# Residual add of the first layer's turnover stage moved from the vector engine to GpSimd, with the layer-norm statistics staggered one group behind

A Trainium2 kernel in raw Bass, reviewed for correctness before it was run.

## The reference

~~~python
import numpy as np
import jax
import jax.numpy as jnp
def _softmax(x, axis=-1):
    return jax.nn.softmax(x, axis=axis)
def _gelu(x):
    return jax.nn.gelu(x, approximate=True)
def _silu(x):
    return jax.nn.silu(x)
def _sigmoid(x):
    return jax.nn.sigmoid(x)
def _layernorm(x, axis=-1, eps=1e-05):
    m = jnp.mean(x, axis=axis, keepdims=True)
    v = jnp.var(x, axis=axis, keepdims=True)
    return (x - m) / jnp.sqrt(v + eps)
def _scatter_add(tgt, idx, src, axis=0):
    return tgt.at[idx].add(src)
def _segment_sum(src, seg, n):
    return jax.ops.segment_sum(src, seg, n)
kernel_name = 'mk_recurrent_d2_jaxref_r4_5d888d'
def setup_inputs(seed: int=0):
    np.random.seed(seed)
    _w = jnp.asarray
    def _L0_attn_setup():
        import jax, jax.numpy as jnp
        import numpy as np
        DT_MIN, DT_MAX, STAB_EPS, RMS_EPS = (0.0001, 10.0, 1e-08, 1e-06)
        def soft_clamp(x, mn=DT_MIN, mx=DT_MAX):
            center = (mx + mn) / 2.0
            half = (mx - mn) / 2.0
            return center + half * jnp.tanh((x - center) / half)
        key = jax.random.key(seed)
        ks = jax.random.split(key, 8)
        B, L, D, N = (1, 1024, 256, 16)
        s = D ** (-0.5)
        x = jax.random.normal(ks[0], (B, L, D), jnp.float32)
        A_log = jnp.broadcast_to(jnp.log(jnp.arange(1, N + 1, dtype=jnp.float32)), (D, N))
        W_delta = jax.random.normal(ks[1], (D, D), jnp.float32) * s
        b_delta = jax.random.normal(ks[2], (D,), jnp.float32) * 0.1
        W_B = jax.random.normal(ks[3], (D, N), jnp.float32) * s
        W_C = jax.random.normal(ks[4], (D, N), jnp.float32) * s
        D_skip = jax.random.normal(ks[5], (D,), jnp.float32) * 0.1 + 1.0
        norm_weight = jnp.ones((D,), jnp.float32)
        return {'x': x, 'A_log': A_log, 'W_delta': W_delta, 'b_delta': b_delta, 'W_B': W_B, 'W_C': W_C, 'D_skip': D_skip, 'norm_weight': norm_weight}
    _L0_attn_in = _L0_attn_setup()
    def _L0_ffn_setup():
        import jax, jax.numpy as jnp
        import numpy as np
        D_MODEL = 256
        EXPERT_DIM = 128
        N_EXPERTS = 8
        TOP_K = 2
        def _sq_relu(h):
            return jnp.square(jax.nn.relu(h))
        key = jax.random.key(seed)
        ks = jax.random.split(key, 6)
        s = 0.02
        x = jax.random.normal(ks[0], (2, 512, D_MODEL), dtype=jnp.float32)
        Ws1 = jax.random.normal(ks[1], (D_MODEL, EXPERT_DIM), dtype=jnp.float32) * s
        Ws2 = jax.random.normal(ks[2], (EXPERT_DIM, D_MODEL), dtype=jnp.float32) * s
        W1 = jax.random.normal(ks[3], (N_EXPERTS, D_MODEL, EXPERT_DIM), dtype=jnp.float32) * s
        W2 = jax.random.normal(ks[4], (N_EXPERTS, EXPERT_DIM, D_MODEL), dtype=jnp.float32) * s
        Wr = jax.random.normal(ks[5], (D_MODEL, N_EXPERTS), dtype=jnp.float32) * s
        return {'x': x, 'Ws1': Ws1, 'Ws2': Ws2, 'W1': W1, 'W2': W2, 'Wr': Wr}
    _L0_ffn_in = _L0_ffn_setup()
    def _L1_attn_setup():
        import jax, jax.numpy as jnp
        import numpy as np
        EMBED_DIM = 256
        NUM_HEADS = 16
        EFF_HEADS = NUM_HEADS // 2
        HEAD_DIM = EMBED_DIM // NUM_HEADS
        LAMBDA_INIT = 0.8
        B, N = (2, 512)
        key = jax.random.key(seed)
        ks = jax.random.split(key, 14)
        s = 0.02
        return {'x': jax.random.normal(ks[0], (B, N, EMBED_DIM), dtype=jnp.float32), 'Wq': jax.random.normal(ks[1], (EMBED_DIM, EMBED_DIM), dtype=jnp.float32) * s, 'bq': jnp.zeros((EMBED_DIM,), dtype=jnp.float32), 'Wk': jax.random.normal(ks[2], (EMBED_DIM, EMBED_DIM), dtype=jnp.float32) * s, 'bk': jnp.zeros((EMBED_DIM,), dtype=jnp.float32), 'Wv': jax.random.normal(ks[3], (EMBED_DIM, EMBED_DIM), dtype=jnp.float32) * s, 'bv': jnp.zeros((EMBED_DIM,), dtype=jnp.float32), 'Wp': jax.random.normal(ks[4], (EMBED_DIM, EMBED_DIM), dtype=jnp.float32) * s, 'bp': jnp.zeros((EMBED_DIM,), dtype=jnp.float32), 'lambda_q1': jax.random.normal(ks[5], (EFF_HEADS, 1, HEAD_DIM), dtype=jnp.float32) * s, 'lambda_k1': jax.random.normal(ks[6], (EFF_HEADS, 1, HEAD_DIM), dtype=jnp.float32) * s, 'lambda_q2': jax.random.normal(ks[7], (EFF_HEADS, 1, HEAD_DIM), dtype=jnp.float32) * s, 'lambda_k2': jax.random.normal(ks[8], (EFF_HEADS, 1, HEAD_DIM), dtype=jnp.float32) * s}
    _L1_attn_in = _L1_attn_setup()
    def _L1_ffn_setup():
        import jax, jax.numpy as jnp
        import numpy as np
        B, C, D = (2, 512, 256)
        I = 512
        E, K = (8, 2)
        CF = 1.25
        key = jax.random.key(seed)
        k1, k2, k3, k4 = jax.random.split(key, 4)
        scale = 0.02
        return {'hidden_states': jax.random.normal(k1, (B, C, D), jnp.float32), 'Wg': jax.random.normal(k2, (E, D), jnp.float32) * scale, 'W1': jax.random.normal(k3, (E, D, 2 * I), jnp.float32) * scale, 'W2': jax.random.normal(k4, (E, I, D), jnp.float32) * scale}
    _L1_ffn_in = _L1_ffn_setup()
    _d = {'L0_attn_x': _L0_attn_in['x'], 'L0_attn_A_log': _L0_attn_in['A_log'], 'L0_attn_W_delta': _L0_attn_in['W_delta'], 'L0_attn_b_delta': _L0_attn_in['b_delta'], 'L0_attn_W_B': _L0_attn_in['W_B'], 'L0_attn_W_C': _L0_attn_in['W_C'], 'L0_attn_D_skip': _L0_attn_in['D_skip'], 'L0_attn_norm_weight': _L0_attn_in['norm_weight'], 'L0_ffn_Ws1': _L0_ffn_in['Ws1'], 'L0_ffn_Ws2': _L0_ffn_in['Ws2'], 'L0_ffn_W1': _L0_ffn_in['W1'], 'L0_ffn_W2': _L0_ffn_in['W2'], 'L0_ffn_Wr': _L0_ffn_in['Wr'], 'L1_attn_Wq': _L1_attn_in['Wq'], 'L1_attn_bq': _L1_attn_in['bq'], 'L1_attn_Wk': _L1_attn_in['Wk'], 'L1_attn_bk': _L1_attn_in['bk'], 'L1_attn_Wv': _L1_attn_in['Wv'], 'L1_attn_bv': _L1_attn_in['bv'], 'L1_attn_Wp': _L1_attn_in['Wp'], 'L1_attn_bp': _L1_attn_in['bp'], 'L1_attn_lambda_q1': _L1_attn_in['lambda_q1'], 'L1_attn_lambda_k1': _L1_attn_in['lambda_k1'], 'L1_attn_lambda_q2': _L1_attn_in['lambda_q2'], 'L1_attn_lambda_k2': _L1_attn_in['lambda_k2'], 'L1_ffn_Wg': _L1_ffn_in['Wg'], 'L1_ffn_W1': _L1_ffn_in['W1'], 'L1_ffn_W2': _L1_ffn_in['W2']}
    _x0 = _d['L0_attn_x']
    _d['L0_attn_x'] = jax.random.normal(jax.random.fold_in(jax.random.key(seed), 1), (4, 2048, 256), dtype=_x0.dtype)
    del _x0
    return _d
def reference(L0_attn_x, L0_attn_A_log, L0_attn_W_delta, L0_attn_b_delta, L0_attn_W_B, L0_attn_W_C, L0_attn_D_skip, L0_attn_norm_weight, L0_ffn_Ws1, L0_ffn_Ws2, L0_ffn_W1, L0_ffn_W2, L0_ffn_Wr, L1_attn_Wq, L1_attn_bq, L1_attn_Wk, L1_attn_bk, L1_attn_Wv, L1_attn_bv, L1_attn_Wp, L1_attn_bp, L1_attn_lambda_q1, L1_attn_lambda_k1, L1_attn_lambda_q2, L1_attn_lambda_k2, L1_ffn_Wg, L1_ffn_W1, L1_ffn_W2):
    def _L0_attn_ref(x, A_log, W_delta, b_delta, W_B, W_C, D_skip, norm_weight):
        import jax, jax.numpy as jnp
        import numpy as np
        DT_MIN, DT_MAX, STAB_EPS, RMS_EPS = (0.0001, 10.0, 1e-08, 1e-06)
        def soft_clamp(x, mn=DT_MIN, mx=DT_MAX):
            center = (mx + mn) / 2.0
            half = (mx - mn) / 2.0
            return center + half * jnp.tanh((x - center) / half)
        rms = jnp.sqrt(jnp.mean(x * x, axis=-1, keepdims=True) + RMS_EPS)
        xn = norm_weight * x / rms
        delta = soft_clamp(jax.nn.softplus(xn @ W_delta + b_delta))
        Bp = xn @ W_B
        C = xn @ W_C
        A = -jnp.exp(A_log)
        half_dA = 0.5 * delta[..., None] * A
        denom_inv = 1.0 / jnp.maximum(1.0 - half_dA, STAB_EPS)
        A_bar = (1.0 + half_dA) * denom_inv
        B_bar = jnp.sqrt(delta)[..., None] * Bp[:, :, None, :] * denom_inv
        Bx = B_bar * xn[..., None]
        def step(h, inp):
            a_t, bx_t, c_t = inp
            h = a_t * h + bx_t
            y_t = jnp.einsum('bdn,bn->bd', h, c_t)
            return (h, y_t)
        h0 = jnp.zeros((x.shape[0], A.shape[0], A.shape[1]), x.dtype)
        seq = (jnp.moveaxis(A_bar, 1, 0), jnp.moveaxis(Bx, 1, 0), jnp.moveaxis(C, 1, 0))
        _, ys = jax.lax.scan(step, h0, seq)
        y = jnp.moveaxis(ys, 0, 1) + D_skip * xn
        return y
    def _L0_ffn_ref(x, Ws1, Ws2, W1, W2, Wr):
        import jax, jax.numpy as jnp
        import numpy as np
        D_MODEL = 256
        EXPERT_DIM = 128
        N_EXPERTS = 8
        TOP_K = 2
        def _sq_relu(h):
            return jnp.square(jax.nn.relu(h))
        shape = x.shape
        xf = x.reshape(-1, D_MODEL)
        out_shared = _sq_relu(xf @ Ws1) @ Ws2
        logits = xf @ Wr
        top_vals, top_idx = jax.lax.top_k(logits, TOP_K)
        rw = jax.nn.softmax(top_vals.astype(jnp.float32), axis=-1).astype(x.dtype)
        onehot = jax.nn.one_hot(top_idx, N_EXPERTS, dtype=x.dtype)
        prob = jnp.einsum('tk,tke->te', rw, onehot)
        prob = jnp.trunc(prob)
        h = _sq_relu(jnp.einsum('td,edf->tef', xf, W1))
        y = jnp.einsum('tef,efd->ted', h, W2)
        out_routed = jnp.einsum('ted,te->td', y, prob)
        return (out_shared + out_routed).reshape(shape)
    def _L1_attn_ref(x, Wq, bq, Wk, bk, Wv, bv, Wp, bp, lambda_q1, lambda_k1, lambda_q2, lambda_k2):
        import jax, jax.numpy as jnp
        import numpy as np
        EMBED_DIM = 256
        NUM_HEADS = 16
        EFF_HEADS = NUM_HEADS // 2
        HEAD_DIM = EMBED_DIM // NUM_HEADS
        LAMBDA_INIT = 0.8
        B, N = (2, 512)
        Bb, Nn, C = x.shape
        H, H2, hd = (NUM_HEADS, EFF_HEADS, HEAD_DIM)
        scale = hd ** (-0.5)
        q = (x @ Wq.T + bq).reshape(Bb, Nn, H, hd).transpose(0, 2, 1, 3)
        k = (x @ Wk.T + bk).reshape(Bb, Nn, H, hd).transpose(0, 2, 1, 3)
        v = (x @ Wv.T + bv).reshape(Bb, Nn, H, hd).transpose(0, 2, 1, 3)
        q1, q2 = (q[:, :H2], q[:, H2:])
        k1, k2 = (k[:, :H2], k[:, H2:])
        v1, v2 = (v[:, :H2], v[:, H2:])
        l1 = jnp.exp(jnp.minimum((lambda_q1 * lambda_k1).sum((-1, -2)), 5.0))
        l2 = jnp.exp(jnp.minimum((lambda_q2 * lambda_k2).sum((-1, -2)), 5.0))
        lv = (l1 - l2 + LAMBDA_INIT).mean()
        a1 = jax.nn.softmax(jnp.einsum('bhnd,bhmd->bhnm', q1, k1) * scale, axis=-1)
        x1 = jnp.einsum('bhnm,bhmd->bhnd', a1, v1).transpose(0, 2, 1, 3).reshape(Bb, Nn, C // 2)
        a2 = jax.nn.softmax(jnp.einsum('bhnd,bhmd->bhnm', q2, k2) * scale, axis=-1)
        x2 = jnp.einsum('bhnm,bhmd->bhnd', a2, v2).transpose(0, 2, 1, 3).reshape(Bb, Nn, C // 2)
        out = jnp.concatenate([x1 - lv * x2, x2], axis=-1) @ Wp.T + bp
        return out
    def _L1_ffn_ref(hidden_states, Wg, W1, W2):
        import jax, jax.numpy as jnp
        import numpy as np
        B, C, D = (2, 512, 256)
        I = 512
        E, K = (8, 2)
        CF = 1.25
        Bx, Cx, d = hidden_states.shape
        N = Bx * Cx
        cap = int(N * K * CF / E)
        x = hidden_states.reshape(N, d)
        logits = x @ Wg.T
        top_v, top_i = jax.lax.top_k(logits, K)
        gates = jax.nn.softmax(top_v, axis=-1)
        flat_e = top_i.reshape(N * K)
        gates_f = gates.reshape(N * K)
        tok = jnp.repeat(jnp.arange(N), K)
        onehot = jax.nn.one_hot(flat_e, E, dtype=jnp.int32)
        pos = jnp.cumsum(onehot, axis=0) - 1
        pos_f = jnp.take_along_axis(pos, flat_e[:, None], axis=1)[:, 0]
        keep = pos_f < cap
        pos_safe = jnp.where(keep, pos_f, cap)
        exp_batches = jnp.zeros((E, cap, d), x.dtype).at[flat_e, pos_safe].set(x[tok], mode='drop')
        h = jnp.einsum('ecd,edf->ecf', exp_batches, W1)
        inp, gate = jnp.split(h, 2, axis=-1)
        h = jax.nn.gelu(inp, approximate=False) * gate
        exp_out = jnp.einsum('eci,eid->ecd', h, W2)
        gathered = exp_out[flat_e, jnp.minimum(pos_safe, cap - 1)]
        contrib = jnp.where(keep, gates_f, 0.0)[:, None] * gathered
        out = jax.ops.segment_sum(contrib, tok, num_segments=N)
        return out.reshape(Bx, Cx, d)
    x = L0_attn_x
    xn = _layernorm(x, axis=-1)
    s = _L0_attn_ref(xn, L0_attn_A_log, L0_attn_W_delta, L0_attn_b_delta, L0_attn_W_B, L0_attn_W_C, L0_attn_D_skip, L0_attn_norm_weight)
    g = _silu(_L0_ffn_ref(xn, L0_ffn_Ws1, L0_ffn_Ws2, L0_ffn_W1, L0_ffn_W2, L0_ffn_Wr))
    x = x + s * g
    xn = _layernorm(x, axis=-1)
    s = _L1_attn_ref(xn, L1_attn_Wq, L1_attn_bq, L1_attn_Wk, L1_attn_bk, L1_attn_Wv, L1_attn_bv, L1_attn_Wp, L1_attn_bp, L1_attn_lambda_q1, L1_attn_lambda_k1, L1_attn_lambda_q2, L1_attn_lambda_k2)
    g = _silu(_L1_ffn_ref(xn, L1_ffn_Wg, L1_ffn_W1, L1_ffn_W2))
    x = x + s * g
    return x
_drawn_inputs = setup_inputs
def setup_inputs(seed=0):
    import zlib
    import numpy as np
    out = dict(_drawn_inputs(seed))
    spreads = {'L0_attn_norm_weight': (1.0, 0.6),
     'L1_attn_bq': (0.0, 0.8),
     'L1_attn_bk': (0.0, 2.0),
     'L1_attn_bv': (0.0, 0.8),
     'L1_attn_bp': (0.0, 0.8)}
    factors = {'L0_attn_A_log': 4.697,
     'L0_attn_W_delta': 8.0,
     'L0_attn_b_delta': 8.0,
     'L0_attn_W_B': 2.945,
     'L0_attn_W_C': 2.91,
     'L0_attn_D_skip': 8.0,
     'L1_attn_Wq': 8.0,
     'L1_attn_Wk': 8.0,
     'L1_attn_Wv': 8.0,
     'L1_attn_Wp': 8.0,
     'L1_attn_lambda_q1': 21.831,
     'L1_attn_lambda_k1': 8.0,
     'L1_attn_lambda_q2': 8.0,
     'L1_attn_lambda_k2': 64.0,
     'L1_ffn_Wg': 8.0,
     'L1_ffn_W1': 8.0,
     'L1_ffn_W2': 8.0}
    for name, (base, spread) in spreads.items():
        noise = np.random.default_rng([zlib.crc32(name.encode()), seed]).standard_normal(out[name].shape)
        drawn = base * np.exp(spread * noise) if base else spread * noise
        out[name] = jnp.asarray(drawn.astype(out[name].dtype))
    for name, factor in factors.items():
        out[name] = (out[name] * factor).astype(out[name].dtype)
    return out
~~~

## The kernel before

This version passed the check below.

Parts that the change does not touch are left out, as marked.

~~~python
import numpy as np
import concourse.bass as bass
from concourse import mybir
from contextlib import ExitStack
from collections import namedtuple
F32 = mybir.dt.float32
BF16 = mybir.dt.bfloat16
F16 = mybir.dt.float16
I32 = mybir.dt.int32
U32 = mybir.dt.uint32
ALU = mybir.AluOpType
ACT = mybir.ActivationFunctionType
AX_X = mybir.AxisListType.X
P = 128
B, L, D = 4, 2048, 256
NS = 16
T = B * L
KD = D // P
TILES = L // P
HALF = L // 2
BANK = 512
DT_MIN, DT_MAX, RMS_EPS, LN_EPS = 0.0001, 10.0, 1e-06, 1e-05
CENTER, HALFSPAN = (DT_MAX + DT_MIN) / 2.0, (DT_MAX - DT_MIN) / 2.0
# ... lines 24 to 26 left out
CAP = int(T * 2 * 1.25 / E1)
SLOTS = E1 * CAP
ROWS = 512
PER = CAP // ROWS
BLOCKS = E1 * PER
WIDE1, WIDE2 = KD * 2 * I1, (I1 // P) * D
X_EXP = 10
FAR = float(1 << 20)
H1, HD = 16, 16
SCALE = HD ** -0.5
PART_EXP, ROW_EXP = 13, 15
VW = D + E1
def named(**parts):
    return namedtuple("Parts", parts)(**parts)
def stage_sems(nc, ctx, stage, names):
    found = {n: ctx.enter_context(nc.semaphore(f"{stage}_{n}")) for n in names.split()}
# ... lines 43 to 51 left out
QBUFS = 4
def turnover(nc, done, nxt, io, m):
    with ExitStack() as ctx:
        s = stage_sems(nc, ctx, f"turn{0 if nxt is None else nxt + 1}",
                       "pstats pmv proot prstd pms prr x0 xr turned_r ev_r z zb t_abs t_exp t_ln sp th delta lnd sq u "
                       "bc bcx p1 r1 p2 r2 turned_x ev_x "
                       "sig silu turned_y g x1 stats mv root rstd xn stored turned_n ev_n "
                       "v v_out v_st0 v_st1 top idx lg chain counts base_ok gates gated kept "
                       "logit lgt stop diff ex s1 s2 prob pmax count flag hid relu sqr out acc "
# ... lines 61 to 63 left out
        xp = tiled(flat3(m.x0T))
        x0 = m.nat
        sig = tiled(m.work[:, 0:4096])
        t1 = m.work[:, 0:4096].rearrange("p (k t) -> p k t", k=KD)
        xr = tiled(m.work[:, 4096:8192])
# ... lines 69 to 80 left out
        POS_DONE = 14
        first = done is None
        with nc.Block() as block:
            @block.sync
            def _(sp):
                if first:
                    return
                x1 = io.x1[done:done + 1, :, :].rearrange("o (i p) d -> p (o i) d", p=P)
                for g in range(2):
                    rows = bass.ts(g, 8)
                    sp.wait_ge(s.x1, 8 * (g + 1))
                    sp.dma_start(x1[:, rows, :], m.x[:, rows, :]).then_inc(s.stored, 16)
                for g in range(4):
                    sp.wait_ge(s.v_out, 4 * (g + 1))
# ... lines 95 to 256 left out
                    counts()
                    shared()
                    projections(0, 16)
                if nxt is not None:
                    pe.wait_ge(s.pmax, 1)
                    pe.matmul(m.bank[4][0:1, 0:1], m.pmax, m.ones[:, 0:1], start=True, stop=True).then_inc(s.count, 1)
            @block.vector
            def _(dve):
                n_chain = [0]
                def then(ins):
                    n_chain[0] += 1
                    ins.then_inc(s.chain, 1)
                    dve.wait_ge(s.chain, n_chain[0])
                def prep_stats():
                    if not first:
                        for i in range(TILES):
                            dve.bn_stats(m.stats[:, i, :], xp[:, i, :]).then_inc(s.pstats, 1)
                        for i in range(TILES):
                            dve.wait_ge(s.pstats, i + 1)
                            dve.bn_aggr(pm[:, i, :], m.stats[:, i, :]).then_inc(s.pmv, 1)
                    dve.wait_ge(s.proot, 1)
                    dve.reciprocal(psm[:, 1, :], psm[:, 0, :]).then_inc(s.prstd, 1)
                    dve.wait_ge(s.prstd, 1)
                    dve.tensor_tensor(psm[:, 2, :], psm[:, 1, :], psm[:, 1, :], ALU.mult).then_inc(s.pms, 1)
                    dve.wait_ge(s.pms, 1)
                    if not first:
                        dve.wait_ge(s.pmv, TILES)
                    dve.tensor_tensor(psm[:, 3, :], psm[:, 2, :], pm[:, :, 1], ALU.mult).then_inc(s.pms, 1)
                def prep_norm():
                    for i in range(TILES):
                        if not first:
                            dve.wait_ge(s.silu, i // 4 + 1)
                        dve.tensor_scalar(x0[:, i, :], xp[:, i, :], pm[:, i, 0:1], psm[:, 1, i:i + 1],
                                          ALU.subtract, ALU.mult).then_inc(s.x0, 1)
                        if i == 1:
                            dve.wait_ge(s.proot, 2)
                            dve.reciprocal(psm[:, 5, :], psm[:, 4, :]).then_inc(s.prr, 1)
                def sums(g):
                    if g == 0 and nxt is not None:
                        dve.wait_ge(s.pmv, TILES)
                    dve.wait_ge(s.silu, g + 1)
                    for i in range(4 * g, 4 * g + 4):
                        dve.wait_ge(s.turned_y, i // 2 * 2 + 2)
                        dve.tensor_tensor(sig[:, i, :], sig[:, i, :], m.bank[i // 2 % 4][:, (i % 2) * D:(i % 2 + 1) * D], ALU.mult).then_inc(s.g, 1)
                    for i in range(4 * g, 4 * g + 4):
                        dve.wait_ge(s.g, i + 1)
                        dve.tensor_tensor(m.x[:, i, :], m.x[:, i, :], sig[:, i, :], ALU.add).then_inc(s.x1, 1)
                    for i in range(4 * g, 4 * g + 4):
                        dve.wait_ge(s.x1, i + 1)
                        dve.bn_stats(m.stats[:, i, :], m.x[:, i, :]).then_inc(s.stats, 1)
                    for i in range(4 * g, 4 * g + 4):
                        dve.wait_ge(s.stats, i + 1)
                        dve.bn_aggr(mv[:, i, :], m.stats[:, i, :]).then_inc(s.mv, 1)
                def norm():
                    dve.wait_ge(s.root, 1)
                    dve.reciprocal(sm[:, 1, :], sm[:, 0, :]).then_inc(s.rstd, 1)
                    dve.wait_ge(s.rstd, 1)
                    dve.wait_ge(s.mv, TILES)
                    if nxt is not None:
                        dve.wait_ge(s.turned_r, 8)
                    for i in range(TILES):
                        dve.tensor_scalar(xn[:, i, :], m.x[:, i, :], mv[:, i, 0:1], sm[:, 1, i:i + 1],
                                          ALU.subtract, ALU.mult).then_inc(s.xn, 1)
                def soft_abs():
                    if not first:
                        dve.wait_ge(s.x1, TILES)
                    for k in range(KD):
                        dve.wait_ge(s.zb, 4 * (k + 1))
                        dve.scalar_tensor_tensor(t1[:, k, :], m.lnd[:, k, :], -1.0, m.lnd[:, k, :], ALU.mult, ALU.max).then_inc(s.t_abs, 1)
                def soft_plus():
                    for k in range(KD):
                        dve.wait_ge(s.t_ln, k + 1)
                        dve.scalar_tensor_tensor(m.lnd[:, k, :], m.lnd[:, k, :], 0.0, t1[:, k, :], ALU.max, ALU.add).then_inc(s.sp, 1)
                def split_high():
                    dve.wait_ge(s.p1, 1)
                    dve.tensor_tensor(r1, bcx, m.bc3[:], ALU.subtract).then_inc(s.r1, 1)
                def split_low():
                    dve.wait_ge(s.r1, 1)
                    dve.tensor_copy(m.bc3[32:64, :], r1[32:64, :]).then_inc(s.r2, 1)
                    dve.wait_ge(s.p2, 1)
                    dve.tensor_tensor(m.bc3[64:96, :], r1[64:96, :], p2[64:96, :], ALU.subtract).then_inc(s.r2, 1)
                def clamp():
                    for k in range(KD):
                        dve.wait_ge(s.th, k + 1)
                        dve.tensor_scalar(m.lnd[:, k, :], m.lnd[:, k, :], HALFSPAN, CENTER, ALU.mult, ALU.add).then_inc(s.delta, 1)
                def inputs():
                    for k in range(KD):
                        dve.wait_ge(s.sq, k + 1)
                        dve.tensor_tensor(m.u[:, k, :], t1[:, k, :], m.xrT[:, k, :], ALU.mult).then_inc(s.u, 1)
                def values_out():
                    dve.wait_ge(s.stored, 32)
                    dve.wait_ge(s.xn, TILES)
                    for i in range(TILES):
# ... lines 350 to 353 left out
                        dve.wait_ge(s.v, i + 1)
                        dve.tensor_tensor(vs[:, q % 2, i % 4, :], m.bank[i % 4][:, 0:VW], m.bvg, ALU.add).then_inc(s.v_out, 1)
                        if i % 4 == 3:
                            for r in range(i - 3, i + 1):
# ... lines 358 to 362 left out
                def choose():
# ... lines 364 to 367 left out
                    for k in range(2):
                        then(dve.tensor_tensor(oh[:, k, :, :], m.eid.unsqueeze(1).to_broadcast([P, TILES, E1]),
                                               fidx[:, k, :].unsqueeze(2).to_broadcast([P, TILES, E1]), ALU.is_equal))
                    then(dve.tensor_tensor(oh[:, 2, :, :], oh[:, 0, :, :], oh[:, 1, :, :], ALU.add))
                    then(dve.tensor_copy(base[:, :, 0:1], base[:, :, TILES:TILES + 1]))
                def place_rows():
                    dve.wait_ge(s.counts, 1)
                    then(dve.tensor_copy(m.count.rearrange("p e i -> p i e"), m.bank[1][:, 0:TILES * E1].rearrange("p (i e) -> p i e", e=E1)))
                    for e in range(E1):
                        dve.tensor_tensor_scan(base[:, e, 1:TILES + 1], m.ones[:, 0:TILES], m.count[:, e, :], base[:, e, 0:1],
                                               ALU.mult, ALU.add).then_inc(s.chain, 1)
                    n_chain[0] += E1
                    dve.wait_ge(s.chain, n_chain[0])
                    then(dve.tensor_tensor(pos, base[:, :, 0:TILES].rearrange("p e i -> p i e"),
                                           m.bank[0][:, 0:TILES * E1].rearrange("p (i e) -> p i e", e=E1), ALU.add))
                    assert n_chain[0] == POS_DONE
                    for k in range(2):
                        place, keep, slot, near = (tmp[:, 4 * k + q, :] for q in range(4))
                        then(dve.tensor_tensor(oh[:, k, :, :], oh[:, k, :, :], pos, ALU.mult))
                        then(dve.tensor_reduce(place, oh[:, k, :, :], AX_X, ALU.add))
                        then(dve.tensor_scalar(keep, place, float(CAP), None, ALU.is_lt))
                        then(dve.scalar_tensor_tensor(slot, fidx[:, k, :], float(CAP), place, ALU.mult, ALU.add))
                        then(dve.scalar_tensor_tensor(slot, keep, -FAR, slot, ALU.mult, ALU.add))
                        then(dve.tensor_scalar(m.sidx[:, k, :], slot, FAR, None, ALU.add))
                        dve.sem_inc(s.base_ok, 1)
                        then(dve.tensor_scalar(near, place, float(CAP - 1), None, ALU.min))
                        then(dve.scalar_tensor_tensor(near, fidx[:, k, :], float(CAP), near, ALU.mult, ALU.add))
                        then(dve.tensor_copy(m.gidx[:, k, :], near))
                        then(dve.tensor_tensor(m.dgate[:, k, :], top[:, :, k], top[:, :, 1 - k], ALU.subtract))
# ... lines 397 to 410 left out
                def shared_prob():
                    dve.wait_ge(s.ex, 1)
                    dve.tensor_scalar(t[:, 2, :], t[:, 1, :], 1.0, None, ALU.add).then_inc(s.s1, 1)
                    dve.wait_ge(s.s1, 1)
                    dve.tensor_scalar(t[:, 3, :], t[:, 2, :], 1.0, None, ALU.is_equal).then_inc(s.s2, 1)
# ... lines 416 to 421 left out
                def shared_out():
                    dve.wait_ge(s.turned_x, 8)
                    for i in range(TILES):
                        dve.wait_ge(s.out, i + 1)
                        dve.tensor_copy(m.nat[:, i, :], m.bank[5 + i % 3][:, 0:D]).then_inc(s.acc, 1)
                def split_projections(lo, hi):
                    for n in range(lo, hi):
                        w, k = n // 8, n // 4 % 2
                        dve.wait_ge(s.q1, n + 1)
                        dve.scalar_tensor_tensor(parts[1][:, n % QBUFS, :], m.bank[(n + 2) % 4], (m.bq, m.bk)[w][:, k:k + 1], parts[0][:, n % QBUFS, :],
                                                 ALU.add, ALU.subtract).then_inc(s.q2, 1)
                def bound_projections():
                    flat = lambda w: w.rearrange("p c n -> p (c n)")
                    for w, weight in enumerate((m.wq, m.wk)):
                        dve.tensor_tensor(m.wsq[:, w, :], flat(weight), flat(weight), ALU.mult).then_inc(s.squares, 1)
                    then(dve.tensor_tensor(m.bqk, m.bqk, m.bqk, ALU.mult))
                    then(dve.tensor_reduce(m.qkn[:, 2:4], m.bqk, AX_X, ALU.max))
                    dve.wait_ge(s.colsum, 1)
                    then(dve.tensor_reduce(m.qkn[:, 0:2], m.bank[0].rearrange("p (w n) -> p w n", w=2), AX_X, ALU.max))
                    then(dve.tensor_scalar(m.qkn[:, 0:4], m.qkn[:, 0:4], 1e-30, None, ALU.max))
                    dve.sem_inc(s.bound, 1)
                def scale_projections():
                    bits = lambda ap: ap.bitcast(I32)
                    size, power, factor = m.qkn[:, 4:6], m.qkn[:, 6:8], m.qkn[:, 8:10]
                    dve.wait_ge(s.broot, 1)
                    then(dve.scalar_tensor_tensor(size, m.qkn[:, 0:2], float(D) ** 0.5, m.qkn[:, 2:4], ALU.mult, ALU.add))
                    then(dve.tensor_scalar(bits(power), bits(size), 0x7F800000, None, ALU.bitwise_and))
                    then(dve.tensor_scalar(bits(factor), bits(power), -1.0, float((2 * 127 + PART_EXP - 1) << 23), ALU.mult, ALU.add))
                    then(dve.tensor_tensor(size[:, 0:1], power[:, 0:1], power[:, 1:2], ALU.mult))
                    dve.tensor_scalar(io.score_scale, size[:, 0:1], SCALE * 2.0 ** (-2 * (PART_EXP - 1)), None, ALU.mult).then_inc(s.scaled, 1)
                    for w, pair in enumerate(((m.wq, m.bq), (m.wk, m.bk))):
                        for x in pair:
                            dve.tensor_scalar(x, x, factor[:, w:w + 1], None, ALU.mult).then_inc(s.scaled, 1)
                if first:
                    prep_stats()
                    prep_norm()
                    bound_projections()
                    soft_abs()
                    split_high()
                    scale_projections()
                    soft_plus()
                    shared_top()
                    clamp()
                    split_low()
                    shared_out()
                    inputs()
                    shared_prob()
                elif nxt is None:
                    for g in range(4):
                        sums(g)
                    norm()
                    values_out()
                    choose()
                    place_rows()
                    gate_rows()
                    split_projections(0, 16)
                else:
                    prep_stats()
                    prep_norm()
                    for g in range(4):
                        sums(g)
                    norm()
                    soft_abs()
                    split_high()
                    values_out()
                    choose()
                    split_low()
                    place_rows()
                    soft_plus()
                    clamp()
                    shared_top()
                    shared_out()
                    inputs()
                    shared_prob()
                    gate_rows()
                    split_projections(0, 16)
                if nxt is not None:
                    dve.wait_ge(s.count, 1)
                    dve.tensor_copy(m.taken, m.bank[4][0:1, 0:1]).then_inc(s.flag, 1)
            @block.scalar
            def _(act):
                def silu_half():
                    for g in range(4):
                        act.activation(sig[:, bass.ts(g, 4), :], m.nat[:, bass.ts(g, 4), :], ACT.Sigmoid).then_inc(s.sig, 1)
                def prep_roots():
                    if not first:
                        act.wait_ge(s.pmv, TILES)
                    act.activation(psm[:, 0, :], pm[:, :, 1], ACT.Sqrt, bias=m.eps[:, 0:1]).then_inc(s.proot, 1)
                    act.wait_ge(s.pms, 2)
                    act.activation(psm[:, 4, :], psm[:, 3, :], ACT.Sqrt, bias=m.eps[:, 1:2]).then_inc(s.proot, 1)
                def prep_rms():
                    for i in range(TILES):
                        act.wait_ge(s.prr, 1)
                        act.wait_ge(s.x0, i + 1)
                        act.activation(xr[:, i, :], x0[:, i, :], ACT.Identity, scale=psm[:, 5, i:i + 1]).then_inc(s.xr, 1)
                def evac_r():
                    for n in range(8):
                        g, k = n // KD, n % KD
                        act.wait_ge(s.turned_r, n + 1)
                        act.activation(m.xrT[:, k, bass.ts(g, BANK)], m.bank[4 + n % 4], ACT.Identity, scale=m.nw[:, k:k + 1]).then_inc(s.ev_r, 1)
                def biased(lo, hi):
                    for j in range(lo, hi):
                        k, g = j // 4, j % 4
                        act.wait_ge(s.z, j + 1)
                        act.activation(m.lnd[:, k, bass.ts(g, BANK)], m.bank[4 + j % 4], ACT.Identity, bias=m.bd[:, k:k + 1]).then_inc(s.zb, 1)
                def root():
# ... lines 528 to 603 left out
                    evac_r()
                    biased(0, 8)
                    bound_roots()
                    bc_out()
                    bc_high()
                    evac_x(0, 8)
                    soft()
                    tanhs()
                    bc_low()
                    hidden()
                    logs()
                    roots_out()
                    shared_ex()
                elif nxt is None:
                    silu_half()
                    root()
                    evac_n()
                    gates()
                    split_projections(0, 16)
                else:
                    silu_half()
                    prep_roots()
                    prep_rms()
                    evac_r()
                    biased(0, 8)
                    root()
                    bc_out()
                    bc_high()
                    evac_x(0, 4)
                    evac_n()
                    bc_low()
                    soft()
                    evac_x(4, 8)
                    hidden()
                    tanhs()
                    logs()
                    roots_out()
                    shared_ex()
                    gates()
                    split_projections(0, 16)
            @block.gpsimd
            def _(pool):
                if first:
                    return
                for g in range(4):
                    four = bass.ts(g, 4)
                    pool.wait_ge(s.sig, g + 1)
                    pool.tensor_tensor(sig[:, four, :], sig[:, four, :], m.nat[:, four, :], ALU.mult).then_inc(s.silu, 1)
                pool.wait_ge(s.xn, TILES)
                for k in range(2):
                    pool.wait_ge(s.base_ok, 2 * k + 1)
                    for i in range(TILES):
                        pool.indirect_dma_start(io.xd, bass.IndirectOffsetOnAxis(ap=m.sidx[:, k, i:i + 1], axis=0), xn[:, i, :], None,
                                                bounds_check=SLOTS - 1, oob_is_err=False).then_inc(io.scattered, 16)
                pool.wait_ge(io.scattered, (done + 1) * 16 * 2 * TILES)
        s.clear()
UNITS = 2 * KD * NS
def scan_batch(nc, b, io, m):
    with ExitStack() as ctx:
        s = stage_sems(nc, ctx, f"scan{b}", "x_in zeroed b_psum c_psum b_sbuf inv decay wa wb bx h hc y_added carried y_out")
        work = lambda n: m.work[:, bass.ts(n, HALF)]
        inv, w, bx, h, hc = ([work(2 * n), work(2 * n + 1)] for n in range(5))
        flat = lambda pair: pair[:].rearrange("p a b -> p (a b)")
        y, pC, pB, pdec = m.pair[0], m.pair[1], m.pair[2], m.pair[3]
        SPLIT, SKIP_AT = 432, (4, 9)
        LO, HI = slice(0, SPLIT), slice(SPLIT, HALF)
        def unit(i):
            half, k, n = i // (KD * NS), i // NS % KD, i % NS
            return half * HALF, k, n
        with nc.Block() as block:
            @block.sync
            def _(sp):
                def load(dst, at):
                    sp.dma_start(dst, io.x[at:at + 1, :, :].rearrange("o (i p) d -> p (o i) d", p=P)).then_inc(s.x_in, 16)
                load(m.x, b)
                if b + 1 < B:
                    load(m.x0T.rearrange("p k t -> p (k t)").rearrange("p (i d) -> p i d", d=D), b + 1)
                sp.wait_ge(s.x_in, 32 if b + 1 < B else 16)
                if b == 0:
                    for part in range(B):
                        sp.dma_start(io.xd[bass.ts(part, SLOTS // B), :].rearrange("(p q) d -> p q d", p=P),
                                     m.zero.unsqueeze(1).to_broadcast([P, SLOTS // B // P, D])).then_inc(s.zeroed, 16)
                    sp.wait_ge(s.zeroed, 16 * B)
            @block.tensor
            def _(pe):
                def spread(dst, row, t0):
                    for q in range(2):
                        mm = pe.matmul(dst[:, q, :], m.sel[:, bass.ts(row, P)], m.bc3[:, t0 + BANK * q:t0 + BANK * (q + 1)],
                                       start=True, stop=True)
                    return mm
                def spread_b(i):
                    t0, k, n = unit(i)
# ... lines 696 to 784 left out
            def _(dve):
# ... lines 786 to 797 left out
                for i in range(UNITS):
# ... lines 799 to 806 left out
                    dve.tensor_tensor_scan(h[i % 2], flat(pdec), bx[i % 2], m.carry[:, k, n:n + 1] if t0 else 0.0,
                                           ALU.mult, ALU.add).then_inc(s.h, 1)
                    if i + 2 < UNITS:
                        weigh(i + 2)
# ... lines 811 to 816 left out
def routed_expert(nc, e, m):
    with ExitStack() as ctx:
# ... lines 819 to 821 left out
        with nc.Block() as block:
# ... lines 823 to 843 left out
            def _(dve):
                for i in range(TILES):
                    dve.wait_ge(s.out, i + 1)
                    dve.scalar_tensor_tensor(m.nat[:, i, :], m.bank[4 + i % 4][:, 0:D], m.prob[:, i, bass.ds(e, 1)],
                                             m.nat[:, i, :], ALU.mult, ALU.add).then_inc(s.acc, 1)
        s.clear()
def load_expert(nc, w1, w2, m):
# ... lines 851 to 859 left out
def build_first_layer(nc, io):
    with ExitStack() as ctx:
        t = {}
        def sb(name, shape, dt=F32):
            made = ctx.enter_context(nc.sbuf_tensor("l0_" + name, shape, dt))
            t[name] = made[:]
        sb("x", [P, TILES, D])
        sb("nat", [P, TILES, D])
        sb("x0T", [P, KD, L])
        sb("xrT", [P, KD, L])
# ... lines 870 to 904 left out
        with ExitStack() as c2:
            with nc.Block() as block:
# ... lines 907 to 931 left out
                def _(dve):
# ... lines 933 to 946 left out
                    for k in range(KD):
                        dve.tensor_scalar(m.dskip[:, k, :], m.ident[:], m.ds[:, k:k + 1], None, ALU.mult)
                    dve.tensor_scalar(m.ainv[:], m.alog[:], -1.0, LN2, ALU.mult, ALU.add)
                    dve.tensor_scalar(m.adec[:], m.alog[:], -0.5, LN2 / 2, ALU.mult, ALU.add)
        s.clear()
        ps = ctx.enter_context(nc.psum_tensor("l0_ps", [P, 8, BANK], F32))
# ... lines 953 to 965 left out
LAMBDA_INIT = 0.8
HEADS = B * H1
STACK = 3 * HD
QB, QG = 1024, 256
KT = L // P
FT = 4
EX0, AV0, RF0, OS0 = 3, 3, 2, 64
LOAD = 16 * 10
ROW = 64 * 1
ATT_SEMS = "init loaded v_loaded v_free score ex av o_copy o_st0 o_st1 ring ring_free mfin mhi mlo mrow"
# ... lines 976 to 1003 left out
def run_experts(nc, io, m, a):
    with ExitStack() as ctx:
        s = stage_sems(nc, ctx, "exp", "squares norms limits scales scales_step whi wlo turned xhi xlo hid gelu prod hhi hlo out y split spread ones ident_in lam_in late_in lam_prod lam_sum lam_low lam_ex lam_diff lam_mean")
        xl, st = (io.xg0, io.xg1), (io.yg0, io.yg1)
        FIRST, TURN, HID, Y = m.pair[0], m.bank[2], m.bank[3:6], m.bank[6:8]
        RT, MT = ROWS // P, I1 // P
        PEAK_AT, HIGH_AT, LOW_AT = 4, 11, 12
        PREPARE, DIVIDE = 2, 3
        W1, W2 = slice(0, WIDE1), slice(WIDE1, WIDE1 + WIDE2)
        AFTER_ALL = PEAK_AT + 16
# ... lines 1014 to 1022 left out
        with nc.Block() as block:
# ... lines 1024 to 1223 left out
            def _(dve):
                def scales(e):
# ... lines 1226 to 1237 left out
                    then(dve.tensor_scalar(bits(f[:, P1:P1 + 2]), bits(f[:, 0:2]), 23, None, ALU.logical_shift_right))
                    then(dve.tensor_scalar(bits(f[:, R1:R1 + 2]), bits(f[:, P1:P1 + 2]), 129.0, None, ALU.add))
                    then(dve.tensor_scalar(bits(f[:, P1:P1 + 2]), bits(f[:, R1:R1 + 2]), 1, 23, ALU.logical_shift_right, ALU.logical_shift_left))
                    then(dve.tensor_scalar(bits(f[:, R1:R1 + 2]), bits(f[:, P1:P1 + 2]), -1.0, float(254 << 23), ALU.mult, ALU.add))
                    then(dve.tensor_scalar(f[:, A1:A1 + 2], f[:, R1:R1 + 2], 2.0 ** 14, None, ALU.mult))
                    then(dve.tensor_scalar(f[:, IA:IA + 1], f[:, P1:P1 + 1], 2.0 ** -(14 + X_EXP), None, ALU.mult))
# ... lines 1244 to 1280 left out
                def mix_sums():
# ... lines 1282 to 1285 left out
                    for n in range(2):
                        dve.tensor_reduce(m.lsum[:, n, :], m.lam[:, 2 * n, :].rearrange("p (h d) -> p h d", d=HD), AX_X, ALU.add).then_inc(s.lam_sum, 1)
                    dve.wait_ge(s.lam_sum, 2)
                    dve.tensor_scalar(m.lsum[:, 2:4, :], m.lsum[:, 0:2, :], 5.0, None, ALU.min).then_inc(s.lam_low, 1)
                def mix_mean():
                    dve.wait_ge(s.lam_ex, 1)
                    dve.tensor_tensor(m.lsum[:, 0, :], m.lsum[:, 4, :], m.lsum[:, 5, :], ALU.subtract).then_inc(s.lam_diff, 1)
                    dve.wait_ge(s.lam_diff, 1)
                    dve.tensor_scalar(m.lsum[:, 1, :], m.lsum[:, 0, :], LAMBDA_INIT, None, ALU.add).then_inc(s.lam_diff, 1)
                    dve.wait_ge(s.lam_diff, 2)
                    dve.tensor_reduce(m.lm[:, 0:1], m.lsum[:, 1, :], AX_X, ALU.add).then_inc(s.lam_mean, 1)
                    dve.wait_ge(s.lam_mean, 1)
                    dve.tensor_scalar(m.nlam, m.lm[:, 0:1], -1.0 / 8, None, ALU.mult).then_inc(s.lam_mean, 1)
# ... lines 1299 to 1343 left out
def combine_experts(pool, io, m, s, load_sums, load_piece, divide):
    PACE = 7
    LOAD_BEHIND, DIVIDE_BEHIND = (4, 9, 13), (5, 10, 14)
    PARTS = TILES // FT
# ... lines 1348 to 1354 left out
    for b in range(B):
# ... lines 1356 to 1359 left out
        for part in range(PARTS):
# ... lines 1361 to 1377 left out
            pool.wait_ge(m.gated, done + 1)
            pool.tensor_tensor(m.fsum, m.y[:, 0, :, :], m.y[:, 1, :, :], ALU.add).then_inc(m.summed, 1)
            pool.wait_ge(m.summed, done + 1)
            if done in LOAD_BEHIND:
# ... lines 1382 to 1387 left out
def attend(nc, io, m, s):
    ring, S, O = [m.pair[0], m.pair[1]], [m.bank[4], m.bank[5], m.bank[6]], m.bank[7][:, 0:QG]
    o_st = (s.o_st0, s.o_st1)
    SLOTS_A, PAIRS = KT // 2, KT
    NRING = 2 * SLOTS_A
    PRO = 4 * SLOTS_A
    HIGH_AT, LOW_AT, COPY_AT = 1, 3, (0, 1, 1)
    CHUNKS = 4 * SLOTS_A
# ... lines 1396 to 1399 left out
    with nc.Block() as block:
# ... lines 1401 to 1429 left out
        def _(pool):
# ... lines 1431 to 1440 left out
            def divide(b):
# ... lines 1442 to 1444 left out
                for q in range(4):
# ... lines 1446 to 1453 left out
                    pool.wait_ge(m.scaled, done)
                    pool.tensor_tensor(part[:, 0, :], part[:, 0, :], m.rec[:, 0, :], ALU.add).then_inc(m.mixed, 1)
                    pool.wait_ge(m.mixed, done)
            combine_experts(pool, io, m, s, load_sums, load_piece, divide)
            pool.dma_start(m.f0, io.f[0:1, :, :, :].rearrange("o p g (i d) -> (o p) (g i) d", d=D)).then_inc(m.early, 16)
            pool.dma_start(m.x10, io.x1[0:1, :, :].rearrange("o (i p) d -> p (o i) d", p=P)).then_inc(m.early, 16)
            pool.wait_ge(m.early, 32)
        @block.tensor
# ... lines 1462 to 1579 left out
def output_batches(nc, io, m):
    with ExitStack() as ctx:
        s = stage_sems(nc, ctx, "output", "in1 in2 in3 o_in h_in sums_in recip rec_out rec_in spread divided mix out sig silu prod sum st0 st1 st2 st3")
        loaded, st = (None, s.in1, s.in2, s.in3), (s.st0, s.st1, s.st2, s.st3)
        PARTS = TILES // FT
        JOBS = B * PARTS
        F = [m.f0, m.f12[:, 0, :, :], m.f12[:, 1, :, :]]
        X = [m.x10, m.x12[:, 0, :, :], m.x12[:, 1, :, :]]
        LAST = B - 1
        SPREAD_AT = 2 * PARTS
# ... lines 1590 to 1596 left out
        with nc.Block() as block:
            @block.sync
            def _(sp):
                def load(b):
                    sp.dma_start(F[b % 3], io.f[b:b + 1, :, :, :].rearrange("o p g (i d) -> (o p) (g i) d", d=D)).then_inc(loaded[b], 16)
                    sp.dma_start(X[b % 3], io.x1[b:b + 1, :, :].rearrange("o (i p) d -> p (o i) d", p=P)).then_inc(loaded[b], 16)
                def store(b):
                    out = io.out[b:b + 1, :, :].rearrange("o (i p) d -> p (o i) d", p=P)
# ... lines 1605 to 1649 left out
            def _(dve):
                def heads():
                    dve.wait_ge(s.o_in, 32)
                    for g in range(PARTS):
# ... lines 1654 to 1656 left out
                        dve.wait_ge(s.divided, g + 1)
                        dve.scalar_tensor_tensor(part[:, 0, :], part[:, 1, :], m.nlam[:, 0:1], part[:, 0, :], ALU.mult, ALU.add).then_inc(s.mix, 1)
                dve.wait_ge(s.sums_in, 16)
                dve.reciprocal(m.sums3, m.sums3).then_inc(s.recip, 1)
                for j in range(JOBS):
                    b, four = rows(j)
                    if j == SPREAD_AT:
                        heads()
                    dve.wait_ge(s.out, j + 1)
                    dve.wait_ge(s.silu, j + 1)
                    if j >= 2:
                        dve.wait_ge(s.sum, j - 1)
                    dve.tensor_tensor(m.s[:, j % 2, :, :], job_pair(j).rearrange("p a (c d) -> p (a c) d", d=D), F[b % 3][:, four, :], ALU.mult).then_inc(s.prod, 1)
                    dve.wait_ge(s.prod, j + 1)
                    dve.tensor_tensor(X[b % 3][:, four, :], X[b % 3][:, four, :], m.s[:, j % 2, :, :], ALU.add).then_inc(s.sum, 1)
            @block.scalar
            def _(act):
                act.dma_start(m.sums3, io.ot[h0:h0 + H1, HD, :].rearrange("h (a t) -> h a t", t=QG)).then_inc(s.sums_in, 16)
                for j in range(JOBS):
                    b, four = rows(j)
                    if j == 2:
                        act.wait_ge(s.recip, 1)
# ... lines 1679 to 1684 left out
                    if j >= 2:
                        act.wait_ge(s.silu, j - 1)
                    act.activation(m.sig[:, j % 2, :, :], F[b % 3][:, four, :], ACT.Sigmoid).then_inc(s.sig, 1)
            @block.gpsimd
            def _(pool):
                for j in range(JOBS):
                    b, four = rows(j)
                    pool.wait_ge(s.sig, j + 1)
                    pool.tensor_tensor(F[b % 3][:, four, :], F[b % 3][:, four, :], m.sig[:, j % 2, :, :], ALU.mult).then_inc(s.silu, 1)
        s.clear()
def build_second_layer(nc, io):
    with ExitStack() as ctx:
        t = {}
        def sb(name, shape, dt=F32, c=ctx):
            t[name] = c.enter_context(nc.sbuf_tensor("at_" + name, shape, dt))[:]
        ps = ctx.enter_context(nc.psum_tensor("at_ps", [P, 8, BANK], F32))
# ... lines 1701 to 1705 left out
        NT, ROW = KD * L, TILES * D
# ... lines 1707 to 1714 left out
        with ExitStack() as c2:
# ... lines 1716 to 1723 left out
            for n in ("looked_up", "gate_ready", "moved", "gated", "summed", "early", "n_in", "sums_in", "recip", "rec_out", "divided", "scaled", "mixed"):
                t[n] = c2.enter_context(nc.semaphore(n))
            sb("wparts", [P, 2, 2, WIDE1 + WIDE2], F16, c2)
            RT, MT = ROWS // P, I1 // P
# ... lines 1728 to 1741 left out
        with ExitStack() as c2:
            sb("n3", [P, KD, L], F32, c2); sb("rec3", [H1, L], F32, c2); sb("sums3", [P, QG], F32, c2); sb("heads", [H1, KD, P], F32, c2)
            sb("f12", [P, 2, TILES, D], F32, c2); sb("x12", [P, 2, TILES, D], F32, c2)
            sb("sig", [P, 2, FT, D], F32, c2); sb("s", [P, 2, FT, D], F32, c2)
            m = named(**t)
            output_batches(nc, io, m)
def build(nc, io):
    with ExitStack() as ctx:
        kept = {n: ctx.enter_context(nc.semaphore(n)) for n in ("scattered", "x_first0", "x_first1", "wg0", "xg0", "xg1", "yg0", "yg1")}
        score_scale = ctx.enter_context(nc.sbuf_tensor("score_scale", [P, 1], F32))[:]
# ... lines 1752 to 1754 left out
def kernel(**inputs):
# ... lines 1756 to 1760 left out
    def put(name, x):
        x = np.ascontiguousarray(x)
        arrays[f"in_{name}"] = x
        drams[name] = nc.dram_tensor(f"in_{name}", x.shape, mybir.dt.from_np(x.dtype), kind="ExternalInput").ap()
    def scratch(name, shape, dt):
        drams[name] = nc.dram_tensor(name, shape, dt, kind="Internal").ap()
# ... lines 1767 to 1790 left out
    put("eid", np.tile(np.arange(E1, dtype=np.float32), (P, 1)))
    scratch("x1", (B, L, D), F32)
    scratch("qp", (B, H1, HD, 2, L), F16)
    scratch("kp", (B, H1, HD, 2, L), F16)
# ... lines 1795 to 1802 left out
    drams["out"] = nc.dram_tensor("out_0", (B, L, D), F32, kind="ExternalOutput").ap()
# ... lines 1804 to 1807 left out
~~~

## The change

The turnover stage finishes a batch by forming `x + s * g` and taking layer-norm statistics, while it prepares the next batch. This version takes the residual add off the busy vector engine and gives it to GpSimd in four-tile groups, raising `s.x1` by four per group. GpSimd interleaves the adds with its silu products, each add one group behind. The vector engine runs `sum_stats(g - 1)` after `sums(g)`, so that it has other work while GpSimd adds.

~~~diff
--- before.py
+++ after.py
@@ -297,13 +297,11 @@
                     dve.wait_ge(s.silu, g + 1)
                     for i in range(4 * g, 4 * g + 4):
                         dve.wait_ge(s.turned_y, i // 2 * 2 + 2)
                         dve.tensor_tensor(sig[:, i, :], sig[:, i, :], m.bank[i // 2 % 4][:, (i % 2) * D:(i % 2 + 1) * D], ALU.mult).then_inc(s.g, 1)
+                def sum_stats(g):
+                    dve.wait_ge(s.x1, 4 * (g + 1))
                     for i in range(4 * g, 4 * g + 4):
-                        dve.wait_ge(s.g, i + 1)
-                        dve.tensor_tensor(m.x[:, i, :], m.x[:, i, :], sig[:, i, :], ALU.add).then_inc(s.x1, 1)
-                    for i in range(4 * g, 4 * g + 4):
-                        dve.wait_ge(s.x1, i + 1)
                         dve.bn_stats(m.stats[:, i, :], m.x[:, i, :]).then_inc(s.stats, 1)
                     for i in range(4 * g, 4 * g + 4):
                         dve.wait_ge(s.stats, i + 1)
                         dve.bn_aggr(mv[:, i, :], m.stats[:, i, :]).then_inc(s.mv, 1)
@@ -468,8 +466,11 @@
                     shared_prob()
                 elif nxt is None:
                     for g in range(4):
                         sums(g)
+                        if g:
+                            sum_stats(g - 1)
+                    sum_stats(3)
                     norm()
                     values_out()
                     choose()
                     place_rows()
@@ -479,8 +480,11 @@
                     prep_stats()
                     prep_norm()
                     for g in range(4):
                         sums(g)
+                        if g:
+                            sum_stats(g - 1)
+                    sum_stats(3)
                     norm()
                     soft_abs()
                     split_high()
                     values_out()
@@ -644,12 +648,17 @@
             @block.gpsimd
             def _(pool):
                 if first:
                     return
-                for g in range(4):
-                    four = bass.ts(g, 4)
-                    pool.wait_ge(s.sig, g + 1)
-                    pool.tensor_tensor(sig[:, four, :], sig[:, four, :], m.nat[:, four, :], ALU.mult).then_inc(s.silu, 1)
+                for n in range(5):
+                    if n < 4:
+                        four = bass.ts(n, 4)
+                        pool.wait_ge(s.sig, n + 1)
+                        pool.tensor_tensor(sig[:, four, :], sig[:, four, :], m.nat[:, four, :], ALU.mult).then_inc(s.silu, 1)
+                    if n:
+                        four = bass.ts(n - 1, 4)
+                        pool.wait_ge(s.g, 4 * n)
+                        pool.tensor_tensor(m.x[:, four, :], m.x[:, four, :], sig[:, four, :], ALU.add).then_inc(s.x1, 4)
                 pool.wait_ge(s.xn, TILES)
                 for k in range(2):
                     pool.wait_ge(s.base_ok, 2 * k + 1)
                     for i in range(TILES):
~~~

## The check

The check is the build for the chip, then a run in the instruction-level simulator with its race detector on. The run must end, and the outputs must be finite and agree with the reference within bounds. The ways it can end:

A. it passes
B. a data race: two accesses to the same memory (SBUF, PSUM or DRAM) that nothing orders, a PSUM bank conflict among them
C. a semaphore race: a wait that different increments can meet, or an increment or clear that is not ordered with a wait and can change what the wait sees
D. deadlock or hang: instructions wait on each other for ever, whether the build finds the cycle, the simulator stops, or the run times out
E. NaN or inf turns up in an output or on the way
F. wrong values: finite, but they differ from the reference by more than the check allows
G. a read of memory that was never written or still holds another tile's data, or an access out of bounds
H. the build refuses the kernel: no space, an operand or instruction that the hardware rules do not allow, or a check of the builder such as low-precision accumulation
I. the chip stops the program with an error

## The review, before the run

**Hand-offs of the moved add.** DVE writes `sig[:, i, :]` and raises `s.g`. GpSimd waits `pool.wait_ge(s.g, 4 * n)` before it adds group n-1, so it sees products 0 to 4n-1. That orders the read-after-write on `sig`. `m.x` was loaded in an earlier block.

**Count of `s.x1`.** There are four adds of 4 each, 16 in all.
- `sum_stats(g)` waits 4(g+1), which is met by groups 0 to g.
- SP waits `8 * (g + 1)`, met after groups 1 and 3.
- `soft_abs` waits `TILES` before it overwrites `t1`, which shares bytes with `sig`. All adds are then complete.
- GpSimd alone increments the semaphore, so there is no ambiguous wait.

**Engine rules.** Both operands of the add are fp32 SBUF tiles. The PSUM product stays on DVE. The increment of 4 on a compute instruction is unusual. The Trainium skill's overview gives 1 as the compute increment, so a builder refusal has a small chance.

**Statistics.** `sum_stats` covers groups 0 to 3 once each. `s.stats` and `s.mv` still reach 16 before `norm()`. `xn` is written after `s.mv` is full.

**Last batch (`nxt is None`).** DVE runs `sums(0)`, `sums(1)`, `sum_stats(0)` and so on. `sums(g)` needs silu ≥ g+1. GpSimd issues silu group n before it waits for `s.g` ≥ 4n. At n = 1, silu is already 2 and `sums(0)` supplies g = 4. The pattern repeats up to n = 4, so this branch advances.

**First call.** GpSimd returns at `if first`, and DVE calls neither `sums` nor `sum_stats`. It is unaffected.

**Middle batches (the `else` branch).** This is the least trustworthy place. DVE order is `prep_stats()`, `prep_norm()`, then the `sums` loop. `prep_norm` writes `x0`, which is `m.nat`, the buffer that silu reads. It therefore guards each tile with `dve.wait_ge(s.silu, i // 4 + 1)`, so passing `prep_norm` requires silu to reach 4 before any `sums` has run.

In the old code GpSimd ran all four silu products gated only by `s.sig`, so that always held. In the new loop:
- n = 0: silu product 0, silu = 1. There is no add.
- n = 1: silu product 1, silu = 2. Then `pool.wait_ge(s.g, 4)`.
- Silu product 2 comes only at n = 2, behind that wait in GpSimd's in-order stream.

On DVE, tiles 0 to 3 pass with silu ≥ 1 and tiles 4 to 7 with silu ≥ 2. Tile 8 waits for silu ≥ 3. `s.g` is raised only by the product in `sums`, later in DVE's own stream, so it is still 0.

DVE waits for silu = 3, which GpSimd issues after g ≥ 4. GpSimd waits for g = 4, which DVE issues after `prep_norm`. This is a cycle, and no data or timing can break it. The frozen state is silu = 2, g = 0, x1 = 0, x0 = 8. ACT then stalls in `prep_rms` at tile 8, and SP stalls at x1 ≥ 8.

With B = 4 the branch is taken whenever one batch finishes while another is prepared, first right after batch 0. The left-out lines are unlikely to raise `s.g`: the old code used it as DVE's own count, waiting for i+1 after its own increments.

**Before the stall.** The `x0` writes to tiles 0 to 7 follow the silu reads of the same tiles, so no race precedes it. No add has run yet, so no wrong value or NaN arises from this change.

A repair would issue all four silu products before the first wait on `s.g`.

Chances: A 3%, B 1%, C 1%, D 92%, E 0%, F 1%, G 0%, H 2%, I 0%.

Forecast: D

## The result

The version deadlocked.

~~~text
DeadlockException: Deadlock detected!
simulate(): machine quiescent with 14 timeline(s) still parked — deadlock:
  core 0 I-3517: parked on SemWait { wait: SyncWait { sync_type: semaphore, id: 252, ant_name: Some("turn2_x1"), wait_mode: sem_ge_imm, wait_value: Some(8), wait_reg: None }, receive_overhead_ns: 0 }
  core 0 I-3610: parked on SemWait { wait: SyncWait { sync_type: semaphore, id: 226, ant_name: Some("turn2_xr"), wait_mode: sem_ge_imm, wait_value: Some(12), wait_reg: None }, receive_overhead_ns: 12 }
  core 0 I-4077: parked on SemWait { wait: SyncWait { sync_type: semaphore, id: 249, ant_name: Some("turn2_silu"), wait_mode: sem_ge_imm, wait_value: Some(3), wait_reg: None }, receive_overhead_ns: 7 }
  core 0 I-4079: parked on DeviceAcquire { device: Engine { engine: DVE, component: WAIT_STAGE }, role: OTHER, parts: DeviceParts { mask: 65535, mode: 0 } }
  core 0 I-4081: parked on DeviceAcquire { device: Engine { engine: DVE, component: WAIT_STAGE }, role: OTHER, parts: DeviceParts { mask: 65535, mode: 0 } }
  core 0 I-4083: parked on DeviceAcquire { device: Engine { engine: DVE, component: WAIT_STAGE }, role: OTHER, parts: DeviceParts { mask: 65535, mode: 0 } }
  core 0 I-4085: parked on DeviceAcquire { device: Engine { engine: DVE, component: WAIT_STAGE }, role: OTHER, parts: DeviceParts { mask: 65535, mode: 0 } }
  core 0 I-4087: parked on DeviceAcquire { device: Engine { engine: DVE, component: WAIT_STAGE }, role: OTHER, parts: DeviceParts { mask: 65535, mode: 0 } }
  core 0 I-4089: parked on DeviceAcquire { device: Engine { engine: DVE, component: WAIT_STAGE }, role: OTHER, parts: DeviceParts { mask: 65535, mode: 0 } }
  core 0 I-4091: parked on DeviceAcquire { device: Engine { engine: DVE, component: WAIT_STAGE }, role: OTHER, parts: DeviceParts { mask: 65535, mode: 0 } }
  core 0 I-4094: parked on DeviceAcquire { device: Engine { engine: DVE, component: WAIT_STAGE }, role: OTHER, parts: DeviceParts { mask: 65535, mode: 0 } }
  core 0 I-4575: parked on SemWait { wait: SyncWait { sync_type: semaphore, id: 225, ant_name: Some("turn2_x0"), wait_mode: sem_ge_imm, wait_value: Some(9), wait_reg: None }, receive_overhead_ns: 8 }
  core 0 I-4577: parked on DeviceAcquire { device: Engine { engine: Activation, component: WAIT_STAGE }, role: OTHER, parts: DeviceParts { mask: 65535, mode: 0 } }
  core 0 I-4772: parked on SemWait { wait: SyncWait { sync_type: semaphore, id: 251, ant_name: Some("turn2_g"), wait_mode: sem_ge_imm, wait_value: Some(4), wait_reg: None }, receive_overhead_ns: 8 }
  Core 0: DVE waits for PL, PL waits for DVE.
[cut]
~~~

## The repair

A later version passed the same check. Against the failing version:

~~~diff
--- before.py
+++ after.py
@@ -643,26 +643,27 @@
                     logs()
                     roots_out()
                     shared_ex()
                     gates()
                     split_projections(0, 16)
             @block.gpsimd
             def _(pool):
                 if first:
                     return
-                for n in range(5):
+                behind = 1 if nxt is None else 4
+                for n in range(4 + behind):
                     if n < 4:
                         four = bass.ts(n, 4)
                         pool.wait_ge(s.sig, n + 1)
                         pool.tensor_tensor(sig[:, four, :], sig[:, four, :], m.nat[:, four, :], ALU.mult).then_inc(s.silu, 1)
-                    if n:
-                        four = bass.ts(n - 1, 4)
-                        pool.wait_ge(s.g, 4 * n)
+                    if n >= behind:
+                        four = bass.ts(n - behind, 4)
+                        pool.wait_ge(s.g, 4 * (n - behind + 1))
                         pool.tensor_tensor(m.x[:, four, :], m.x[:, four, :], sig[:, four, :], ALU.add).then_inc(s.x1, 4)
                 pool.wait_ge(s.xn, TILES)
                 for k in range(2):
                     pool.wait_ge(s.base_ok, 2 * k + 1)
                     for i in range(TILES):
                         pool.indirect_dma_start(io.xd, bass.IndirectOffsetOnAxis(ap=m.sidx[:, k, i:i + 1], axis=0), xn[:, i, :], None,
                                                 bounds_check=SLOTS - 1, oob_is_err=False).then_inc(io.scattered, 16)
                 pool.wait_ge(io.scattered, (done + 1) * 16 * 2 * TILES)
         s.clear()
~~~

## Which parts matter

Each of these was run through the same check:

- only the part of the repair at lines 652 to 652 (from `for n in range(5):`) of the failing version: was refused by the build ("IndexError: For AP AP { tensor: Py(0x7f8e48d39ee0), offset: Int(0), ap: BoxedI64Pairs([[4096, 128], [256, 16], [1, 256]]), const_val: None, runtime_checks: RuntimeChecks(None), dep_tracking_offset: None }, index DynSlice(start=16, size=4, step=1), with start_max=16, for dimension 1 is out of range [0, 16). This range may be overly conservative - you can refine it with nc.s_assert_within/ge/le() /   line 1763, in build: build_first_layer(nc, io) /   line 975, in build_first_layer: turnover(nc, b, b + 1 if b + 1 < B else None, io, m)")

## Why

The fault is a two-engine cycle in the middle branch of `turnover`. It comes from the new order of GpSimd's loop and from a wait in `prep_norm()` that the change did not touch.

**DVE, in code order.** The `else` branch runs `prep_stats()`, then `prep_norm()`, then the loop over `sums(g)`. `prep_norm()` writes `x0`, which is `m.nat`. GpSimd still reads `m.nat` for its silu products, so each tile is guarded by `dve.wait_ge(s.silu, i // 4 + 1)`. Tiles 0 to 3 need 1, tiles 4 to 7 need 2, and tile 8 needs 3. In the printed lines `s.g` rises only in `sums`, which stands later in the same stream.

**GpSimd, in code order.** Trip n = 0 issues one silu product and no add. Trip n = 1 issues the second product, then reaches `pool.wait_ge(s.g, 4 * n)`, that is `s.g` ≥ 4. The third product belongs to n = 2 and stands after that wait.

DVE therefore stops at tile 8 with `s.silu` = 2, ahead of every increment of `s.g`. GpSimd stops at `s.g` ≥ 4, ahead of the third increment of `s.silu`. Each waits for an increment that stands behind the other's wait.

The tool shows this state:
- `turn2_silu` is parked at 3 and `turn2_g` at 4, with "DVE waits for PL, PL waits for DVE."
- `sums(2)` also waits for silu ≥ 3, but it comes after `sums(0)` has raised `s.g` to 4. With GpSimd still parked on 4, the DVE wait must be the one in `prep_norm()`.
- `turn2_x0` parked at 9 is `prep_rms` waiting for the ninth tile, so `x0` stands at 8.
- `turn2_x1` parked at 8 is SP's first store wait.
- The wait on `turn2_xr` at 12 is in lines left out. In the printed lines `s.xr` rises only in `prep_rms`, so it is a follower.

The name `turn2` means `nxt` = 1, the first middle turnover. Before the change, all four products were gated only by `s.sig`, so `prep_norm()` always got its four increments.

**The repair.** `behind = 1 if nxt is None else 4` sets the lag by branch. In the middle branch the test `if n >= behind` keeps trips 0 to 3 free of any wait on `s.g`, so all four silu products are issued first. The adds come in trips 4 to 7, with `4 * (n - behind + 1)` giving waits of 4, 8, 12 and 16. `range(4 + behind)` supplies those extra trips. When `nxt` is `None`, `prep_norm()` is not called, and `behind` = 1 gives the same trips and waits as the failing version. This cures the cycle rather than hiding it, since the product that DVE waits for no longer stands behind `s.g`.

The lines depend on each other. The loop-bound part alone was refused by the build. The untouched `if n:` with `bass.ts(n - 1, 4)` gives start 16 at n = 5, as the IndexError says. Had it built, the wait at n = 1 would have remained, and so would the cycle (not run). The lagged condition with `behind` defined but only five trips would add group 0 alone in the middle branch, leaving `s.x1` at 4 and `sum_stats(1)` waiting for 8 (not run).

`sum_stats`, its calls in both branches and `.then_inc(s.x1, 4)` are unchanged in the passing version, so none of them is at fault. The runs do not show whether a lag of 4 in both branches would also pass.

## On a chip

A chip would hang too. The code orders the two waits this way at any timing, and the Trainium skill's page "Debugging Trainium Hangs" lists an unsatisfiable set of semaphore waits among the causes of kernel hangs. No chip run is shown.

## The review in hindsight

The review was right in letter, place and mechanism. The deciding step was to walk the branches separately. The last-batch branch was found to advance, and in the middle branch `prep_norm()` was placed ahead of `sums` in DVE's stream: "passing `prep_norm` requires silu to reach 4 before any `sums` has run".

Counting GpSimd's trips then put the third product behind the wait for `s.g` ≥ 4. The predicted state, silu = 2, g = 0, x1 = 0, x0 = 8, fits every parked wait whose code is printed, and the stage was named correctly as the one right after batch 0. The suggested repair, all four products before the first wait on `s.g`, is what the passing version does in the middle branch.

One doubt proved empty under this check. The increment of 4 on a compute instruction was held as a small risk of refusal, yet the failing version built with it and the passing version keeps it.

## What to carry to other kernels

When a wait is inserted into an engine's loop, everything later in that loop is delayed behind it. List what other engines expect from those later trips, including waits the change does not touch. Repeat the trace for every branch that shares the loop: here one schedule advanced and the other locked. If a lag is changed, the trip count, the guard, the index and the wait value have to change together; the refused partial repair changed the trip count alone, and the index ran out of range.
